# A change to a kernel

A Trainium2 kernel in raw Bass. Each change is traced through the code before it is run; then its result is given, and at the end why.

## The inputs

From the reference program:

~~~python
kernel_name = 'mk_early_fusion_d1_tok_img768_r4_15b259'
~~~

The reference program's inputs, by name, type and shape:

~~~text
x: float32 [32, 224, 224, 3]
txt: float32 [32, 77, 192]
L0_tok_W: float32 [192, 768]
L0_tok_b: float32 [192]
L0_tok_cls_token: float32 [1, 1, 192]
L0_tok_pos_embed: float32 [1, 197, 192]
L0_attn_Wq: float32 [192, 192]
L0_attn_bq: float32 [192]
L0_attn_Wk: float32 [192, 192]
L0_attn_bk: float32 [192]
L0_attn_Wv: float32 [192, 192]
L0_attn_bv: float32 [192]
L0_attn_Wo: float32 [192, 192]
L0_attn_bo: float32 [192]
L0_ffn_Wsc: float32 [192, 4]
L0_ffn_bsc: float32 [4]
L0_ffn_W1c: float32 [4, 192, 768]
L0_ffn_b1c: float32 [4, 768]
L0_ffn_W2c: float32 [4, 768, 192]
L0_ffn_b2c: float32 [4, 192]
L0_ffn_Wsu: float32 [192, 4]
L0_ffn_bsu: float32 [4]
L0_ffn_W1u: float32 [4, 192, 768]
L0_ffn_b1u: float32 [4, 768]
L0_ffn_W2u: float32 [4, 768, 192]
L0_ffn_b2u: float32 [4, 192]
~~~

## The kernel

This version passes the check below. Parts that the changes do not touch are left out, as marked.

~~~python
from contextlib import ExitStack
import numpy as np
import concourse.bass as bass
from concourse import mybir
F32 = mybir.dt.float32
BF16 = mybir.dt.bfloat16
F32R = mybir.dt.float32r
U32 = mybir.dt.uint32
ALU = mybir.AluOpType
ACT = mybir.ActivationFunctionType
AX = mybir.AxisListType
P = 128
# ... lines 13 to 30 left out
N = B * S
# ... lines 32 to 35 left out
ROWS = 256
CT = (N + NX * (ROWS - 1)) // ROWS
UT = (N - CAP + NX * (ROWS - 1)) // ROWS
FIXED = -(-N // ROWS)
DEPTH = 4
TILES = -(-(CT + UT) // DEPTH) * DEPTH
RN = CT * ROWS
# ... lines 43 to 52 left out
KTH = CT
CONSTS = dict(valid=COLS, ids=COLS, away=COLS, seg=NX * COLS, seg9=NX * UNIT, seg96=NX * FLAT, quarter=4, rank=NX, base=2 * NX,
              kth=KTH, tile=TILES, rows=TILES, lane=1, one=2 * NX)
CWIDTH = sum(CONSTS.values())
# ... lines 57 to 66 left out
def item(lag, t):
    if isinstance(lag, str):
        if HURRIED.get(lag) == t:
# ... lines 70 to 73 left out
def ordinals(uses):
    table = {}
    for t in range(TURNS):
        for use, lag in FINAL.get(t, uses) if uses is STEADY else uses:
# ... lines 78 to 88 left out
class Routed:
    def __init__(self, sb):
# ... lines 91 to 95 left out
        self.before = sb("before", [P, P])
# ... lines 97 to 115 left out
        self.srow = sb("srow", [P, CT - FIXED], U32)
# ... lines 117 to 151 left out
def staged_by(n):
    return sum(16 * (GROUP if m % GROUP < GROUP - 1 else GROUP + 3) for m in range(n % 2, n + 1, 2))
# ... lines 154 to 181 left out
def attention(nc, block, sem, H, A, K, rows_d, sorted_d, list_d, out):
    ctx = ExitStack()
    with ctx:
# ... lines 185 to 281 left out
        later = ((w_o, "w_o"), (w_r, "w_r"), (K.before, "before"), (K.consts, "rconsts"))
# ... lines 283 to 390 left out
        def _(pe):
# ... lines 392 to 492 left out
            def rank(u):
# ... lines 494 to 496 left out
                pe.matmul(g[:, 0:n], K.before[:], mine, start=True, stop=True)
# ... lines 498 to 712 left out
        def _(pool):
# ... lines 714 to 744 left out
            def send(t, k):
                n = staging(t)
                if n is not None:
                    send_staged(pool, K, H, sorted_d, n, k)
            for t in map(Turn, range(TURNS)):
# ... lines 750 to 761 left out
                send(t.t, 0)
                if t.at is not None:
                    causal(t.at, 0)
                send(t.t, 1)
# ... lines 766 to 771 left out
                send(t.t, 2)
# ... lines 773 to 1016 left out
                        dve.wait_ge(g_filled[bank("X2t", g - 1)], nth("X2t", g - 1))
                    dve.wait_ge(rstd_ready[LN2T], g + 1)
                    scale(LN2T, 0, xn2t[:], ht[g % 4][:]).then_inc(xn2t_ready, 1)
                if t.mid is not None:
                    b = t.mid
                    dve.wait_ge(r_filled, RND["T", b] + 1)
                    rows = slice(0, JG * SLOT)
                    dve.tensor_reduce(nm[rows, 36:40], R[rows, :, 0:S], AX.X, ALU.max, negate=True).then_inc(r_emptied, 1)
                    x = nm[:, 0:36].rearrange("p (h r) -> p h r", r=3)
                    dve.wait_ge(r_emptied, 4 * b + 3)
                    dve.wait_ge(capped_read, JG * b + JG)
                    dve.tensor_tensor(x[:, :, 2], x[:, :, 1], x[:, :, 2], ALU.min).then_inc(nmax_ready, 1)
                if t.hurried and t.tail[12] == NG - 2:
                    position(t.tail[12])
                if t.tail[10] is not None:
                    g = take("RTt", t.tail[10])
                    emptied("RTt", t.tail[10], dve.tensor_copy(by_token[:, UNIT * t.tail[10] + UNIT - 1, :], g[:, 0:NE]))
                if t.tail[7] is not None:
                    if t.tail[7]:
                        dve.wait_ge(g_filled[bank("ATt", t.tail[7] - 1)], nth("ATt", t.tail[7] - 1))
                    divide("UTt", t.tail[7], 2, attt[:])
                if t.end is not None:
                    g = take("RT", t.end)
                    c = UNIT * (t.end // 4) + 2 * (t.end % 4)
                    emptied("RT", t.end, dve.tensor_copy(by_token[:, c:c + 2, :].rearrange("p c e -> p (c e)"), g[:, 0:2 * NE]))
                if t.tail[10] is not None:
                    dve.wait_ge(g_emptied[bank("RTt", t.tail[10])], nth("RTt", t.tail[10]))
                    if t.hurried:
                        dve.wait_ge(g_emptied[bank("RT", t.end)], nth("RT", t.end))
                    soften(t.tail[10])
                if t.tail[11] is not None:
                    choose(t.tail[11])
                if t.tail[12] is not None and not (t.hurried and t.tail[12] == NG - 2):
                    position(t.tail[12])
                if t.tail[12] == NG - 1:
                    pads()
                if t.t == 4 * (NG - 3) + 13:
                    early_tiles()
                if t.tail[0] is not None:
                    g = t.tail[0]
                    if g:
                        dve.wait_ge(rrt_ready, g)
                    rotate("QKt", g, 2, ropeAt[:], ropeBt[:])
                g = (t.t + 1) // 4
                if t.t % 4 == 3 and g < NG:
                    aggr(LN1T, 1, norm_tail(g))
                    scale_tail(g)
class Tile:
    def __init__(self, quad, i):
        self.quad, self.i, self.n, self.par = quad, i, quad * DEPTH + i, i % 2
        self.number = self.n if isinstance(quad, int) else None
        self.opens = self.number is None or self.number == 0
        self.closes = self.number is None or self.number == STATIC - 1
    def before(self, k):
        return Tile(self.quad, self.i - k) if self.i >= k else Tile(self.quad - 1, self.i - k + DEPTH)
    def next(self):
        return Tile(self.quad + (self.i + 1) // DEPTH, (self.i + 1) % DEPTH)
    def at_least(self, n):
        return self.number is None or self.number >= n
    def sorted(self):
        return self.number is not None and self.number < FIXED
    def both(self):
        return self.number is not None and FIXED <= self.number < CT
    def gathers(self):
        return (self.quad - len(range(self.i, FIXED, DEPTH))) * 32 + 32
    def lists(self):
        return (self.quad - len(range(self.i, FIXED, DEPTH))) * 16 + 16
    def based(self):
        return self.at_least(FIXED)
    def bases(self):
        return (self.quad - len(range(self.i, FIXED, DEPTH))) * 32 + 32
UNITS = GROUP * (NG - 1)
AHEAD = 3
# ... lines 1090 to 1099 stand in the diff
    for n in range(STATIC):
        body(Tile(n // DEPTH, n % DEPTH))
    finish(Tile(STATIC // DEPTH - 1, DEPTH - 1))
    last = load_last(eng)
    with eng.Fori(STATIC // DEPTH, TILES // DEPTH) as quad:
        with eng.If(quad < last + 1):
            for i in range(DEPTH):
                body(Tile(quad, i))
                finish(Tile(quad, i))
        with eng.Else():
            eng.nop()
def experts(nc, block, sem, H, A, K, rows_d, sorted_d, list_d, out):
    ctx = ExitStack()
    with ctx:
        def sb(name, shape, dt=F32):
            return ctx.enter_context(nc.sbuf_tensor(name, shape, dt))
        def ps(name):
            return ctx.enter_context(nc.psum_tensor(name, [P, 512], F32))
        def sems(name, n=DEPTH):
            return [sem(f"{name}{i}") for i in range(n)]
        C, eye, OH, key = K.c, K.ident, K.OH, K.key
        T = sb("T", [P, NX])
        cand = sb("cand", [P, NX])
        step = sb("step", [P, 1])
        gain = sb("gain", [P, NX])
        part = sb("part", [P, NX])
        need = sb("need", [P, NX])
        flag = sb("flag", [P, NX, COLS])
        tie = sb("tie", [P, NX, COLS])
        tie96 = sb("tie96", [P, NX, FLAT])
        run96 = sb("run96", [P, NX, FLAT])
        rk96 = sb("rk96", [P, NX, FLAT])
        mine96 = sb("mine96", [P, NX, NG, 4])
        run_ = sb("run", [P, NX, COLS])
        rk = sb("rk", [P, NX, COLS])
        posf = sb("posf", [P, COLS])
        drop = sb("drop", [P, COLS])
        wrow, lrow, counts, first = K.wrow, K.lrow, K.counts, K.first
        past = sb("late_past", [P, TILES - EARLY, 2 * NX - 1])
        moved = sb("late_moved", [P, TILES - EARLY, 2 * NX - 1])
        tex = sb("late_tex", [P, TILES - EARLY])
        rowf = sb("rowf", [P, TILES - FIXED])
        last_quad = sb("last_quad", [1, 1], U32)
        end_f = sb("end_f", [1, 1])
        quads_f = sb("quads_f", [1, TILES // DEPTH])
        turns_f = sb("turns_f", [1, CT + 1 - FIXED])
        turns = sb("turns", [1, CT + 1 - FIXED], U32)
        warm = sb("warm", [P, 1])
        L = sb("L", [P, TILES * 4])
        gid = [sb(f"gid{i}", [P, 2], U32) for i in range(2 * DEPTH)]
        sid = [sb(f"sid{i}", [P, 2], U32) for i in range(DEPTH)]
        W = [sb(f"W{i}", [P, WCOLS]) for i in range(DEPTH)]
        X = [sb(f"X{i}", [P, 2, RW]) for i in range(DEPTH)]
        late = [sb(f"late_X{i}", [P, 2, RW]) for i in range(DEPTH)]
        base = [sb(f"base_rows{i}", [P, 2, D]) for i in range(DEPTH)]
        XH = [sb(f"XH{i}", [P, 2 * ROWS], F32R) for i in range(2)]
        XL = [sb(f"XL{i}", [P, ROWS], F32R) for i in range(2)]
        Wh = [sb(f"Wh{i}", [P, 2 * FF], F32R) for i in range(2)]
        Wl = [sb(f"Wl{i}", [P, 2 * FF], F32R) for i in range(2)]
        Gl = [sb(f"Gl{i}", [P, FC, ROWS]) for i in range(2)]
        Yb = [sb(f"Yb{i}", [P, 2, D]) for i in range(DEPTH)]
        Y = [sb(f"Y{i}", [P, 2, D]) for i in range(DEPTH)]
        xt_ps, in_col, of_col = (ps(f"{x}_ps") for x in ("xt", "in_col", "of_col"))
        y_ps = [ps(f"y_ps{i}") for i in range(2)]
        h_ps = [ps(f"h_ps{i}") for i in range(3)]
        cnt_ps = in_col[:, 448:448 + NX]
        v = sem("v_steps")
        part_ready, counted = sem("part_ready"), sem("counted")
        ranks_in, ranks_out = sem("ranks_in"), sem("ranks_out")
        placed, ranked = sem("placed"), sem("ranked")
        cleared = sem("cleared")
        sorted_out, spread_out, merged = H.sorted_out, sem("spread_out"), sem("merged")
        list_in = sems("list_in")
        w_in, w2_in = sems("w_in"), sems("w2_in")
        gid_ready, sid_ready = sem("gid_ready"), sem("sid_ready")
        x_in, sorted_in = sems("rows_in"), sems("sorted_in")
        both_in = sems("both_in", CT - FIXED)
        base_in = sems("base_in")
        xt_filled, xh_ready, xt_ready = sem("xt_filled"), sem("xh_ready"), sem("xt_ready")
        wh_ready, wl_ready = sem("wh_ready"), sem("wl_ready")
        h_filled, g_ready = sem("h_filled"), sem("g_ready")
        y_filled, yb_ready, y_ready = sem("y_filled"), sem("yb_ready"), sem("y_ready")
        y_out = sems("y_out")
        apart = {e: sem(f"apart_{i}") for i, e in enumerate((nc.sync.engine, nc.gpsimd.engine))}
        def wait_apart(eng, semaphore, value):
            eng.wait_ge(semaphore, value)
            if not isinstance(value, int):
                eng.sem_inc(apart[eng.engine], 1)
        out_rows = out.rearrange("b s d -> (b s) d")
        all_rows = rows_d.rearrange("b s d -> (b s) d")
        def load_last(eng):
            if eng is not nc.vector:
                eng.wait_ge(placed, 1)
            return eng.value_load(last_quad[0:1, 0:1], min_val=STATIC // DEPTH - 1, max_val=TILES // DEPTH - 1)
        def rows(t):
            return late[t.i] if t.at_least(FIXED) else X[t.i]
        def halves(w, half):
            return w[:, 0:2 * FF].rearrange("p (c h f) -> p c h f", c=2, h=2)[:, :, half, :]
        @block.sync
        def _(sp):
            def load_w(t):
                row = sp.value_load(wrow[0:1, bass.ds(t.n, 1)], min_val=0, max_val=(2 * NX - 1) * P)
                sp.dma_start(W[t.i][:, 0:W2O], A["experts"][bass.ds(row, P), 0:W2O]).then_inc(w_in[t.i], 16)
                if t.sorted():
                    load_sorted(t)
                sp.dma_start(W[t.i][:, W2O:WCOLS], A["experts"][bass.ds(row, P), W2O:WCOLS]).then_inc(w2_in[t.i], 16)
            def load_sorted(t):
                if t.number == 0:
                    for half in range(2):
                        sp.wait_ge(sorted_out[half], 16 * GROUP * len(range(half, GROUP * (NG - 2), 2)))
                if t.number >= DEPTH:
                    sp.wait_ge(sid_ready, t.n - (DEPTH - 1))
                row = sp.value_load(lrow[0:1, bass.ds(t.n, 1)], min_val=0, max_val=NX * RN - ROWS)
                sp.dma_start(X[t.i][:], sorted_d[bass.ds(row, ROWS), :].rearrange("(p k) c -> p k c", k=2)).then_inc(sorted_in[t.i], 16)
            def load_both(n):
                row = sp.value_load(K.srow[0:1, n:n + 1], min_val=0, max_val=NX * RN)
                sp.dma_start(late[(FIXED + n) % DEPTH][:], sorted_d[bass.ds(row, ROWS), :].rearrange("(p k) c -> p k c", k=2)).then_inc(both_in[n], 16)
            def load_list(t):
                if t.at_least(FIXED + DEPTH):
                    wait_apart(sp, list_in[t.i], t.lists() - 16)
                row = sp.value_load(lrow[0:1, bass.ds(t.n, 1)], min_val=0, max_val=NX * RN)
                sp.dma_start(L[:, bass.ds(t.n * 4, 4)], list_d[bass.ds(row, ROWS), :].rearrange("(p k) c -> p (k c)", k=2)).then_inc(list_in[t.i], 16)
            def body(t):
                if t.number == 0:
                    for i in range(DEPTH):
                        load_w(Tile(0, i))
                    for n in (UNITS, UNITS + 1):
                        load_stage(sp, K, H, rows_d, n)
                if t.number == 1:
                    load_stage(sp, K, H, rows_d, UNITS + 2)
                if t.at_least(DEPTH):
                    if t.number == EARLY:
                        sp.wait_ge(placed, 1)
                        for half in range(2):
                            sp.wait_ge(sorted_out[half], 16 * GROUP * len(range(half, GROUP * NG, 2)))
                        sp.wait_ge(H.pads_out, 16 * 2 * NX)
                    if t.number is None:
                        load_list(t)
                    if t.at_least(FIXED + DEPTH):
                        wait_apart(sp, yb_ready, t.n - (DEPTH - 1))
# ... lines 1240 to 1249 stand in the diff
        @block.gpsimd
        def _(pool):
            for n in (UNITS, UNITS + 1):
                prepare(pool, K, H, n)
            for k in range(GROUP):
                send_staged(pool, K, H, sorted_d, UNITS, k)
            pool.sem_inc(gid_ready, FIXED)
            def list_ids(t):
                return L[:, bass.ds(t.n * 4, 4)].rearrange("p (k c) -> p k c", c=2)[:, :, 1]
            def list_scales(t):
                return L[:, bass.ds(t.n * 4, 4)].rearrange("p (k c) -> p k c", c=2)[:, :, 0]
            def gids(t):
                return gid[t.i if t.number is None else t.number % (2 * DEPTH)]
            def target(t):
                return gids(t) if t.at_least(CT) else sid[t.i]
            def cast(t):
                if t.number is None:
                    wait_apart(pool, y_out[t.i], t.quad * 32)
                elif t.number >= FIXED + 2 * DEPTH:
                    pool.wait_ge(x_in[t.i], Tile(t.quad - 2, t.i).gathers())
                wait_apart(pool, list_in[t.i], t.lists())
                pool.tensor_copy(gids(t)[:], list_ids(t)).then_inc(gid_ready, 1)
            def gather(t):
                if t.at_least(FIXED + DEPTH):
                    wait_apart(pool, xt_filled, t.n - (DEPTH - 1))
                if t.both():
                    pool.wait_ge(both_in[t.number - FIXED], 16)
                wait_apart(pool, gid_ready, t.n + 1)
                for k in range(2):
                    pool.indirect_dma_start(late[t.i][:, k, 0:RC], None, all_rows, bass.IndirectOffsetOnAxis(gids(t)[:, k:k + 1], 0),
                                            bounds_check=N - 1, oob_is_err=False).then_inc(x_in[t.i], 16)
            def number(t):
                if t.at_least(DEPTH):
                    wait_apart(pool, y_out[t.i], t.quad * 32)
                if t.sorted():
                    pool.wait_ge(sorted_in[t.i], t.quad * 16 + 16)
                x = rows(t)
                ids = x[:, :, RC + 1] if t.sorted() or t.both() else list_ids(t)
                if t.both():
                    pool.tensor_tensor(x[:, :, RC], x[:, :, RC], list_scales(t), ALU.add).then_inc(merged, 1)
                    pool.tensor_tensor(x[:, :, RC + 1], x[:, :, RC + 1], list_ids(t), ALU.add).then_inc(merged, 1)
                    pool.wait_ge(merged, 3 * (t.number - FIXED) + 2)
                    pool.tensor_scalar(x[:, :, RC + 1], x[:, :, RC + 1], -NOWHERE, None, ALU.add).then_inc(merged, 1)
                    pool.wait_ge(merged, 3 * (t.number - FIXED) + 3)
                pool.tensor_copy(sid[t.i][:], ids).then_inc(sid_ready, 1)
            def fetch(t):
                if t.number is not None and t.number <= CT:
                    if t.number == FIXED:
                        pool.wait_ge(placed, 1)
                        pool.wait_ge(cleared, DEPTH)
                    turned = pool.value_load(turns[0:1, t.number - FIXED:t.number - FIXED + 1], min_val=0, max_val=32)
                    for n in range(t.number - DEPTH, t.number):
                        wait_apart(pool, y_out[n % DEPTH], turned + n // DEPTH * 32)
                if t.at_least(CT):
                    wait_apart(pool, gid_ready, t.n + 1)
                else:
                    number(t)
                    wait_apart(pool, sid_ready, t.n + 1)
                if t.at_least(FIXED + DEPTH):
                    wait_apart(pool, y_ready, t.n - (DEPTH - 1))
                for k in range(2):
                    pool.indirect_dma_start(base[t.i][:, k, :], None, out_rows, bass.IndirectOffsetOnAxis(target(t)[:, k:k + 1], 0),
                                            bounds_check=N - 1, oob_is_err=False).then_inc(base_in[t.i], 16)
            def send(t):
                wait_apart(pool, y_ready, t.n + 1)
                if not t.based():
                    wait_apart(pool, sid_ready, t.n + 1)
                for k in range(2):
                    pool.indirect_dma_start(out_rows, bass.IndirectOffsetOnAxis(target(t)[:, k:k + 1], 0), Y[t.i][:, k, :],
                                            None, bounds_check=N - 1, oob_is_err=False).then_inc(y_out[t.i], 16)
            def body(t):
                if t.number == 1:
                    for k in range(GROUP):
                        send_staged(pool, K, H, sorted_d, UNITS + 1, k)
                if t.number == 2:
                    prepare(pool, K, H, UNITS + 2)
                if t.number == 3:
                    for k in range(GROUP):
                        send_staged(pool, K, H, sorted_d, UNITS + 2, k)
                if t.number is not None and DEPTH <= t.number < DEPTH + NX:
                    if t.number == DEPTH:
                        pool.wait_ge(H.pos_ready, NG + 2)
                    for half in range(2):
                        send_pad(pool, K, sorted_d, half, t.number - DEPTH, H.pads_out)
                if t.number == DEPTH:
                    for x in base:
                        pool.memset(x[:], 0.0).then_inc(cleared, 1)
                if t.number is None:
                    cast(t)
# ... lines 1339 to 1371 stand in the diff
                        send_ids(pool, K, list_d, 1, c, spread_out)
            def finish(t):
                if t.number is not None:
                    send(t.before(1))
                send(t)
                if t.number is None:
                    wait_apart(pool, y_out[t.i], t.quad * 32 + 32)
            tiles(pool, body, load_last, finish)
            for e in y_out:
                pool.wait_ge(e, STATIC // DEPTH * 32)
        @block.tensor
        def _(pe):
            def turn(t):
                if t.sorted():
                    pe.wait_ge(sorted_in[t.i], t.quad * 16 + 16)
                else:
                    pe.wait_ge(x_in[t.i], t.gathers())
                if t.at_least(1):
                    pe.wait_ge(xt_ready, t.n)
                x = rows(t)
                for k in range(2):
                    pe.transpose(xt_ps[:, k * P:(k + 1) * P], x[:, k, 0:P], eye[:])
                    mm = pe.transpose(xt_ps[:, ROWS + k * P:ROWS + (k + 1) * P], x[:, k, D - P:D], eye[:])
                mm.then_inc(xt_filled, 1)
            def up(t):
                for f in range(FC):
                    if f == 0 or f == FC // 2:
                        pe.wait_ge(wl_ready, t.n * 2 + 1 + f // (FC // 2))
                    if f == 0:
                        pe.wait_ge(xt_ready, t.n + 1)
                    if not (t.number == 0 and f < 3):
                        pe.wait_ge(g_ready, t.n * FC + (f - 2))
                    a, b = slice(f * P, (f + 1) * P), slice(FF + f * P, FF + (f + 1) * P)
                    xa, xl, xb = XH[t.par][:, 0:ROWS], XL[t.par][:], XH[t.par][:, ROWS:2 * ROWS]
                    products = ((Wh, a, xa), (Wh, a, xl), (Wl, a, xa), (Wh, b, xb), (Wl, b, xb))
                    for k, (w, cols, x) in enumerate(products):
                        mm = pe.matmul(h_ps[f % 3][:, 0:ROWS], w[t.par][:, cols], x, start=(k == 0), stop=(k == len(products) - 1))
                    mm.then_inc(h_filled, 1)
            def down(t, k):
                if k == 0:
                    pe.wait_ge(g_ready, t.n * FC + FC)
                    pe.wait_ge(w2_in[t.i], t.quad * 16 + 16)
                    if t.at_least(2):
                        pe.wait_ge(yb_ready, t.n - 1)
                for f in range(FC):
                    mm = pe.matmul(y_ps[t.par][:, k * D:(k + 1) * D], Gl[t.par][:, f, k * P:(k + 1) * P],
                                   W[t.i][:, W2O + f * D:W2O + (f + 1) * D], start=(f == 0), stop=(f == FC - 1))
                if k == 1:
                    mm.then_inc(y_filled, 1)
            def ranks(k, src, n):
                pe.wait_ge(ranks_in, k + 1)
                pe.matmul(in_col[:, 0:n], K.before[:], src, start=True, stop=True)
                pe.matmul(of_col[:, 0:n], K.ones[:], src, start=True, stop=True).then_inc(ranks_out, 1)
            def count(n):
                pe.wait_ge(part_ready, n + 1)
                pe.matmul(cnt_ps, K.ones[:], part[:], start=True, stop=True).then_inc(counted, 1)
            def body(t):
                searching = t.number is not None and t.number < SEARCH
                if t.opens:
                    turn(t)
                up(t)
                if searching:
                    count(LEAD + TESTS * t.n)
                if t.number == PLACE:
                    ranks(1, OH[:, 1].rearrange("p e c -> p (e c)"), NX * COLS)
                if not t.closes:
                    turn(t.next())
                if not t.opens:
                    down(t.before(1), 0)
                if searching:
                    count(LEAD + TESTS * t.n + 1)
                if not t.opens:
                    down(t.before(1), 1)
# ... lines 1445 to 1488 left out
        def _(dve):
# ... lines 1490 to 1539 left out
            def add_rest(t):
                if t.at_least(DEPTH):
                    dve.wait_ge(y_out[t.i], t.quad * 32)
                if t.based():
                    dve.wait_ge(base_in[t.i], t.bases())
                dve.wait_ge(yb_ready, t.n + 1)
                x = rows(t)
                for k in range(2):
                    rest = base[t.i][:, k, :] if t.based() else x[:, k, DX:RC]
                    by = x[:, k, RC:RC + 1] if t.sorted() or t.both() else L[:, bass.ds(t.n * 4 + 2 * k, 1)]
                    ins = dve.scalar_tensor_tensor(Y[t.i][:, k, :], Yb[t.i][:, k, :], by, rest, ALU.mult, ALU.add)
                ins.then_inc(y_ready, 1)
            def finish(t):
                if t.number is not None:
                    add_rest(t.before(1))
                add_bias(t)
                add_rest(t)
# ... lines 1557 to 1571 left out
                done(dve.tensor_tensor(tails96(tie96[:]), tail(tie[:]), quarter, ALU.mult))
                dve.sem_inc(ranks_in, 1)
            def drops():
                dve.wait_ge(counted, LEAD + TESTS * SEARCH + 1)
                dve.wait_ge(ranks_out, 1)
                done(dve.tensor_scalar(need[:], cnt_ps, -1.0, float(CAP), ALU.mult, ALU.add))
                n = NX * FLAT
                done(dve.tensor_tensor_scan(flat(run96[:]), C["seg96"], of_col[:, 0:n], 0.0, ALU.mult, ALU.add))
                done(dve.tensor_tensor(flat(rk96[:]), flat(run96[:]), of_col[:, 0:n], ALU.subtract))
                done(dve.tensor_tensor(flat(rk96[:]), flat(rk96[:]), in_col[:, 0:n], ALU.add))
                dve.tensor_copy(full(rk[:]), full96(rk96[:]))
                m = mine96[:].rearrange("p e g q -> p (e g) q")
                done(dve.tensor_tensor(m, tails96(rk96[:]), quarter, ALU.mult))
                done(dve.tensor_reduce(whole(rk[:])[:, :, 8], m, AX.X, ALU.add))
                done(dve.tensor_tensor(rk[:], rk[:], by_e(need[:]), ALU.is_ge))
                done(dve.tensor_tensor(rk[:], rk[:], tie[:], ALU.mult))
                done(dve.tensor_tensor(flag[:], key[:], by_e(T[:]), ALU.is_lt))
                done(dve.tensor_tensor(flag[:], flag[:], OH[:, 0], ALU.mult))
                done(dve.tensor_tensor(flag[:], flag[:], rk[:], ALU.add))
                done(dve.tensor_reduce(drop[:], over_e(flag[:]), AX.X, ALU.add))
                done(dve.tensor_tensor(OH[:, 1], OH[:, 1], by_c(drop[:]), ALU.mult))
                dve.sem_inc(ranks_in, 1)
            def unique_rows():
                dve.wait_ge(ranks_out, 2)
                n = NX * COLS
                done(dve.tensor_tensor_scan(flat(run_[:]), C["seg"], of_col[:, 0:n], 0.0, ALU.mult, ALU.add))
                done(dve.tensor_tensor(flat(rk[:]), flat(run_[:]), of_col[:, 0:n], ALU.subtract))
                done(dve.tensor_tensor(flat(rk[:]), flat(rk[:]), in_col[:, 0:n], ALU.add))
                done(dve.tensor_tensor(rk[:], rk[:], by_e(C["base"][:, NX:2 * NX]), ALU.add))
                done(dve.tensor_tensor(rk[:], rk[:], OH[:, 1], ALU.mult))
                done(dve.tensor_reduce(posf[:], over_e(rk[:]), AX.X, ALU.add))
                done(dve.tensor_scalar(drop[:], drop[:], -AWAY, AWAY, ALU.mult, ALU.add))
                done(dve.tensor_tensor(K.pos[:, 1, :], posf[:], drop[:], ALU.add))
                dve.sem_inc(ranked, 1)
            def unique_tiles():
                done(dve.tensor_tensor(counts[:, 0:NX], K.cnt[:], C["base"][:, 0:NX], ALU.subtract))
                done(dve.tensor_copy(counts[:, NX:2 * NX], run_[:, :, COLS - 1]))
                table(2 * NX, EARLY, TILES)
                done(dve.tensor_tensor(rowf[:], tex[:, FIXED - EARLY:TILES - EARLY], C["rows"][:, FIXED - EARLY:TILES - EARLY], ALU.add))
                done(dve.tensor_scalar(lrow[:, FIXED:TILES], rowf[:], float(ROWS - NX * RN), 0.0, ALU.add, ALU.max))
                done(dve.tensor_scalar(K.srow[:], rowf[:, 0:CT - FIXED], float(NX * RN), None, ALU.min))
                done(dve.tensor_tensor(turns_f[:], C["tile"][0:1, FIXED - EARLY:CT + 1 - EARLY],
                                       first[0:1, NX - 1:NX].broadcast_to([1, CT + 1 - FIXED]), ALU.is_equal))
                done(dve.tensor_scalar(turns[:], turns_f[:], 32.0, None, ALU.mult))
                quads = C["tile"][0:1, 0:TILES:DEPTH]
                done(dve.tensor_scalar(first[0:1, 2 * NX - 1:2 * NX], first[0:1, 2 * NX - 1:2 * NX], float(EARLY), None, ALU.add))
                done(dve.tensor_tensor(quads_f[:], quads, first[0:1, 2 * NX - 1:2 * NX].broadcast_to([1, TILES // DEPTH]), ALU.is_lt))
                done(dve.tensor_reduce(end_f[:], quads_f[:], AX.X, ALU.add))
                done(dve.tensor_scalar(last_quad[:, 0:1], end_f[:], float(STATIC // DEPTH), -1.0, ALU.max, ALU.add))
                dve.sem_inc(placed, 1)
            def body(t):
                searching = t.number is not None and t.number < SEARCH
                if t.opens:
                    split(t, 0)
                    split(t, 1)
                    turned(t)
                if t.number is not None and 0 < t.number <= SEARCH:
                    take(LEAD + TESTS * t.n - 1)
                if searching:
                    test()
                if not t.closes:
                    split(t.next(), 0)
                if searching:
                    take(LEAD + TESTS * t.n)
                    test()
                if not t.closes:
                    turned(t.next())
                if searching:
                    take(LEAD + TESTS * t.n + 1)
                    test()
                if not t.closes:
                    split(t.next(), 1)
                if not t.opens:
# ... lines 1645 to 1655 stand in the diff
                    drops()
                if t.number == PLACE:
                    unique_rows()
                if t.number == PLACE + 1:
                    unique_tiles()
            for k in range(LEAD):
                test()
                take(k)
            tiles(dve, body, load_last, finish)
def build(nc, A, out):
    ctx = ExitStack()
    with ctx:
        K = Routed(lambda name, shape, dt=F32: ctx.enter_context(nc.sbuf_tensor(name, shape, dt)))
        sem = lambda name: ctx.enter_context(nc.semaphore(name))
        H = Handed(sem)
        rows_d = nc.dram_tensor("rows_d", [B, S, RC], F32).ap()
        sorted_d = nc.dram_tensor("sorted_d", [NX * RN + ROWS, RW], F32).ap()
        list_d = nc.dram_tensor("list_d", [ROWS + NX * RN, 2], F32).ap()
        block = ctx.enter_context(nc.Block())
        attention(nc, block, sem, H, A, K, rows_d, sorted_d, list_d, out)
        experts(nc, block, sem, H, A, K, rows_d, sorted_d, list_d, out)
    return nc
IN_NAMES = ["xT", "txt", "ident", "masks", "tmask", "cosw", "sinw", "base", "biasb", "w_emb", "w_qkv", "w_o", "w_r", "rconsts", "before", "experts"]
def layout(I):
    a = {k: np.asarray(v) for k, v in I.items()}
    side, pp = 14, 16
    x = a["x"].reshape(B, side, pp, side, pp, 3).transpose(0, 5, 2, 4, 1, 3).reshape(B, EC, P, NPATCH)
    xT = np.zeros((B, P, EC, NPATCH + 1), np.float32)
    xT[:, :, :, 1:] = x.transpose(0, 2, 1, 3)
    o = {"xT": xT, "txt": a["txt"]}
    o["ident"] = np.eye(P, dtype=np.float32)
    i = np.arange(P)
    o["masks"] = np.where(i[None, :] > i[:, None], BIG, 0.0).astype(np.float32)
    o["tmask"] = np.where(i[None, :TL] > i[:, None] % SLOT, BIG, 0.0).astype(np.float32)
    inv = (1.0 / np.float32(10000.0) ** (np.arange(D // 2, dtype=np.float32) * np.float32(2.0) / np.float32(D))).astype(np.float32)
    ang = (np.concatenate([np.arange(2 * P), 2 * P + np.arange(P) % SLOT]).astype(np.float32)[:, None] * inv[None, :]).astype(np.float32)
    cos = np.repeat(np.cos(ang).astype(np.float32), 2, 1)
    sin = np.repeat(np.sin(ang).astype(np.float32), 2, 1) * np.tile(np.float32([-1, 1]), D // 2)
    tiles = lambda t: np.ascontiguousarray(np.tile(t, (1, 2)).reshape(3, P, 2 * D).transpose(1, 0, 2)).astype(np.float32)
    o["cosw"], o["sinw"] = tiles(cos), tiles(sin)
    pos = np.zeros((2 * P, D), np.float32)
    pos[:NPATCH + 1] = a["L0_tok_pos_embed"][0]
    bias = np.tile(a["L0_tok_b"], (2 * P, 1))
    bias[0] = a["L0_tok_cls_token"][0, 0]
    o["base"] = np.ascontiguousarray(pos.reshape(2, P, D).transpose(1, 0, 2))
    o["biasb"] = np.ascontiguousarray(bias.reshape(2, P, D).transpose(1, 0, 2))
    o["w_emb"] = np.ascontiguousarray(a["L0_tok_W"].T.reshape(EC, P, D).transpose(1, 0, 2))
    def chunks(w, bias):
        c = np.zeros((P, 2, w.shape[1]), np.float32)
        c[:KC, 0], c[:KC, 1], c[KC, 0] = w[:KC], w[KC:], bias
        return c
    o["w_qkv"] = chunks(np.concatenate([a[f"L0_attn_W{k}"] for k in "qkv"], 1), np.concatenate([a[f"L0_attn_b{k}"] for k in "qkv"]))
    o["w_o"] = chunks(a["L0_attn_Wo"], a["L0_attn_bo"])
    o["w_r"] = chunks(np.concatenate([a["L0_ffn_Wsc"], a["L0_ffn_Wsu"]], 1), np.concatenate([a["L0_ffn_bsc"], a["L0_ffn_bsu"]]))
    lane, col = np.arange(P)[:, None], np.arange(COLS)[None, :]
    u, at = col // UNIT, col % UNIT
    tail = at == UNIT - 1
    valid = ~tail | (lane % SLOT < TL)
    ids = np.where(tail, (4 * u + lane // SLOT) * S + 2 * P + lane % SLOT, (4 * u + at // 2) * S + at % 2 * P + lane)
    c = dict(valid=valid, ids=np.where(valid, ids, 0), away=np.where(valid, 0.0, AWAY), seg=np.tile(col > 0, (P, NX)),
             seg9=np.tile(np.arange(UNIT) > 0, (P, NX)), seg96=np.tile(np.arange(FLAT) > 0, (P, NX)),
             quarter=lane // SLOT == np.arange(4)[None, :], rank=np.tile(NX - np.arange(NX), (P, 1)),
             base=np.tile(np.concatenate([RN * np.arange(NX), ROWS + RN * np.arange(NX)]), (P, 1)), kth=np.tile(ROWS * np.arange(KTH), (P, 1)),
             tile=np.tile(np.arange(TILES), (P, 1)), rows=np.tile(ROWS * np.arange(TILES), (P, 1)), lane=lane, one=np.ones((P, 2 * NX)))
    o["rconsts"] = np.concatenate([c[k].astype(np.float32) for k in CONSTS], 1)
    o["before"] = (lane < np.arange(P)[None, :]).astype(np.float32)
    w = np.zeros((2, NX, P, WCOLS), np.float32)
    for i, kind in enumerate("cu"):
        w1 = a[f"L0_ffn_W1{kind}"]
        w[i, :, :, W1O:FF] = w1[:, :P]
        w[i, :, :, FF:B1O] = np.concatenate([w1[:, P:], w1[:, P:]], 1)
        w[i, :, :, W2O:B2O] = a[f"L0_ffn_W2{kind}"].reshape(NX, FC, P, D).transpose(0, 2, 1, 3).reshape(NX, P, FC * D)
# ... lines 1728 to 1743 left out
~~~

## The check

Each version is built for the chip and then run in the instruction-level simulator with its race detector on. The run must end, and the outputs must be finite and agree with the reference within bounds. A version can fail by a data race, a semaphore race, a deadlock, NaN or inf, wrong values, a read of memory that it has not written, or a refusal by the build. The simulator fills memory that was never written with NaN and refuses most reads of bytes that still belong to an earlier tile. The race detector takes semaphore waits and drains, with what follows from them, as order. Queue order serves between TensorE's matmuls and transposes, except in the row-tile case below; on another engine it does not order a compute instruction's write after an earlier compute instruction's read, whatever the distance. It also counts as data races, when nothing orders them, two engines on one PSUM bank and 32-partition quadrant, reads included; two matmuls from different row tiles of one tiling mode into one bank and quadrant; and two Pool instructions in which different Q7 cores both read or both write the same 16 partitions, the cores being counted from each operand's start partition. A wait on an engine's compute instruction covers its earlier compute instructions. Most reads of SBUF or PSUM bytes last written under another tensor's name are refused, padding included.

## Change 1, to the kernel above

~~~diff
--- before.py
+++ after.py
@@ -1090,10 +1090,11 @@
 STATIC = (-(-CT // DEPTH) + 1) * DEPTH
 LEAD, SEARCH, TESTS = 4, 8, 3
 TIES, DROPS, PLACE = SEARCH, SEARCH + 1, SEARCH + 3
-SPREAD = PLACE + 1
-BEFORE = [sum(4 if n < SPREAD + 12 else 3 for n in range(SPREAD, t)) for t in range(FIXED - 2)]
+SPREAD, SPREAD_END = PLACE + 1, FIXED - 1
+BEFORE = [sum(4 if (n - SPREAD) % 4 == 0 else 3 for n in range(SPREAD, t)) for t in range(SPREAD_END + 1)]
 assert (FIXED, CT, STATIC) == (35, 38, 44)
 assert LEAD + SEARCH * TESTS >= 27 and BEFORE[-1] >= COLS
+GATHERED = {SPREAD_END: (FIXED, FIXED + 1), FIXED: (FIXED + 2, FIXED + 3)} | {n: (n + 3,) for n in range(FIXED + 1, STATIC - 3)}
 def static(n):
     return Tile(n // DEPTH, n % DEPTH)
 def tiles(eng, body, load_last, finish):
@@ -1240,10 +1241,12 @@
                     else:
                         sp.wait_ge(y_ready, t.n - (DEPTH - 1))
                     load_w(t)
-                    if t.number == FIXED - AHEAD:
+                    if t.number == SPREAD_END:
                         sp.wait_ge(spread_out, 16 * COLS)
-                    if t.number is not None and FIXED <= t.number + AHEAD < STATIC:
-                        load_list(Tile((t.number + AHEAD) // DEPTH, (t.number + AHEAD) % DEPTH))
+                        for n in range(FIXED, SPREAD_END + AHEAD):
+                            load_list(static(n))
+                    if t.number is not None and SPREAD_END <= t.number < STATIC - AHEAD:
+                        load_list(static(t.number + AHEAD))
                     if EARLY + 2 <= t.n < EARLY + 2 + CT - FIXED if t.number is not None else False:
                         load_both(t.number - EARLY - 2)
             tiles(sp, body, load_last, lambda t: None)
@@ -1339,33 +1342,27 @@
                     gather(t)
                     fetch(t)
                 else:
-                    if 3 <= t.number < FIXED + 3:
+                    if 3 <= t.number < FIXED + 1:
                         send(t.before(3))
-                    if t.number == FIXED + 2:
+                    for n in GATHERED.get(t.number, ()):
+                        cast(static(n))
+                        gather(static(n))
+                    if t.number == FIXED + 1:
+                        send(static(FIXED - 2))
+                        number(static(FIXED - 1))
+                        send(static(FIXED - 1))
                         fetch(static(FIXED))
-                    if FIXED - 2 <= t.number <= CT + 2:
-                        gather(static(t.number + 2))
-                    if FIXED - 3 <= t.number <= CT + 2:
-                        cast(static(t.number + 3))
-                    if t.number in (CT, CT + 1):
-                        send(static(t.number - 3))
-                        fetch(static(t.number - 2))
-                    if t.number == CT + 2:
-                        gather(static(CT + 5))
-                        send(static(CT - 1))
-                        for n in range(CT, CT + 4):
-                            fetch(static(n))
-                    if t.number == CT + 4:
-                        send(static(CT))
-                        send(static(CT + 1))
-                        fetch(static(CT + 4))
-                        fetch(static(CT + 5))
-                    if t.number == CT + 5:
-                        send(static(CT + 2))
-                        send(static(CT + 3))
-                if t.number is not None and 2 <= t.n < FIXED + 2:
+                    if FIXED + 2 <= t.number <= CT + 1:
+                        send(static(t.number - 2))
+                        fetch(static(t.number - 1))
+                    if CT + 2 <= t.number < STATIC:
+                        fetch(static(t.number - 1))
+                        if t.number == STATIC - 1:
+                            fetch(t)
+                        send(static(t.number - 2))
+                if t.number is not None and 2 <= t.n < FIXED + 1:
                     number(t.before(2))
-                if t.number is not None and SPREAD <= t.number < FIXED - 3:
+                if t.number is not None and SPREAD <= t.number < SPREAD_END:
                     if t.number == SPREAD:
                         pool.wait_ge(ranked, 1)
                     for c in range(min(BEFORE[t.number], COLS), min(BEFORE[t.number + 1], COLS)):
@@ -1645,11 +1642,8 @@
                     add_bias(t.before(1))
                     if not t.before(1).based():
                         add_rest(t.before(1))
-                    if t.number in (FIXED + 1, CT, CT + 2):
-                        add_rest(static({FIXED + 1: FIXED, CT: CT - 2, CT + 2: CT - 1}[t.number]))
-                    if t.number in (CT + 4, CT + 5):
-                        add_rest(static(2 * t.number - CT - 8))
-                        add_rest(static(2 * t.number - CT - 7))
+                    if t.number is not None and t.number >= FIXED + 2:
+                        add_rest(t.before(2))
                 if t.number == TIES:
                     ties()
                 if t.number == DROPS:
~~~

### Trace

1. Hunks in diff order.
 - Constants: `SPREAD_END = FIXED - 1` = 34, a new `BEFORE` of 35 entries, and the new dict `GATHERED`.
 - SP body: the `spread_out` wait and first `load_list` calls move from tile 32 to tile 34 (`L`, `list_in`).
 - Pool body: new order of `send`, `cast`, `gather`, `number`, `fetch` for tiles 32 to 43 (`late`, `gid`, `sid`, `base`, `x_in`, `base_in`, `y_out`, `sid_ready`). The spread ends at body 33.
 - DVE body: `add_rest(t.before(2))` from tile 37 on (`Y`, `y_ready`).

2. Spread counts. `BEFORE[34]` sums n = 12..33, 22 terms, of which six (12, 16, 20, 24, 28, 32) are 4 and sixteen are 3, giving 24 + 48 = 72. The old sum to 31 was 12*4 + 8*3 = 72, so `assert ... BEFORE[-1] >= COLS` sees the same number. The last body, 33, indexes `BEFORE[34]`, in range. The `min(..., COLS)` calls partition 0..COLS, so `spread_out` still reaches `16 * COLS`.

3. SP lists. Body 34 loads 35, 36, then `load_list(static(37))`; bodies 35..40 load 38..43. Each tile is loaded once. Tile 39 waits `list_in[3]` >= 32 - 16 = 16 and 43 waits >= 32, both met by earlier loads of that slot. Can the wait at 34 hang? It needs Pool bodies through 33. Pool 33 needs send(30) (`y_ready` >= 31, DVE body 31) and number(31) (`sorted_in[3]` >= 128, loaded by SP body 31). No cycle. `load_w(34)` is issued before that wait, so PE's weights are not held back.

4. `GATHERED` is {34: (35, 36), 35: (37, 38), 36: 39, 37: 40, 38: 41, 39: 42, 40: 43}. Casts run 35..43 in order, after `pool.sem_inc(gid_ready, FIXED)`, so `gid_ready` >= t.n + 1 names the right cast. PE needs turn(35) in body 34, turn(36) in 35, up to turn(43) in 42. The gathers come at Pool 34, 34, 35, 35, 36, 37, 38, 39, 40, never later than the PE body that uses them.

5. Do the gathers deadlock at their own waits? gather(39) at Pool 36 waits `xt_filled` >= 36, which is turn(35) in PE body 34. gather(40) wants 37 (PE 35), gather(43) at Pool 40 wants 40 (PE 38). Lists 38 and 39 come from SP 35 and 36, which wait `y_ready` >= 32 and 33. The both tiles 35, 36, 37 are gathered at 34, 34, 35 against 33, 34, 35 before, so no `both_in` is wanted earlier. SP's body numbers for `load_both` rest on `EARLY`, whose value is left out.

6. gather(39) now precedes number(35), which edits `late[3]`. Does it destroy data? The gather writes `late[t.i][:, k, 0:RC]`; number(35) and add_rest(35) touch columns RC and RC + 1. The bytes are disjoint. Of columns 0:RC of tile 35, turn(35) reads `0:P` and `D - P:D`, covered by `xt_filled`. The same holds for 40 with 36 and 41 with 37.

7. gather(38) moves from body 36 to 35 and fills `late[2]`, which tiles 35, 36 and 37 (slots 3, 0, 1) do not use. Rows skipped by the bounds check need earlier contents; no printed line fills that slot and the diff alters no filler. If it is filled in left-out lines, the ordering there is not visible. `gid` slots for 38..43 are 6, 7, 0, 1, 2, 3; only 43 meets 35's slot, and cast(43) waits `x_in[3]` >= 32, gather(35). Targets of 35..37 are `sid`, so nothing else reads that gid.

8. Pool order. Bodies 3..35 send 0..32 and bodies 2..35 number 0..33. Body 36: send(33), number(34), send(34), fetch(35), which includes number(35). Bodies 37..39: send(35), fetch(36); send(36), fetch(37); send(37), fetch(38). Bodies 40..43: fetch(39), send(38); fetch(40), send(39); fetch(41), send(40); fetch(42), fetch(43), send(41). `finish` sends 42 and 43. All tiles occur once, in order, so `sid_ready` counts hold.

9. `sid` reuse: number(34) waits `y_out[2]` >= 256 (tiles 2..30, send(30) at body 33); number(35) `y_out[3]` >= 256 (send(31) at 34); number(36) `y_out[0]` >= 288 (send(32) at 35); number(37) `y_out[1]` >= 288 (send(33) at 36). All were issued earlier.

10. Out-row ordering. With `turned` 32, fetch(35) wants 256, 288, 288, 288 for tiles 31..34, all sent before it; this is why send(33) and send(34) stand above it. fetch(36) wants `y_out[3]` >= 288, send(35), issued just before; fetch(37) and fetch(38) likewise. With `turned` 0 the waits are 32 lower and already held. fetch(39) onward carries no such wait and can overlap send(38): after the turn at one of tiles 35..38, the tiles are one kind with unique rows, and all sends of the other kind were awaited at the turn. No conflicting row remains.

11. Could two sends on one `y_out` slot fill each other's count? The Trainium skill's DMA page warns about two DMAs in flight sharing a semaphore. number(t) or add_rest(t) waits `y_out[t.i]` >= quad * 32 before send(t), since send waits `y_ready`. The two halves of one tile share 32 and every wait asks for the whole pair. `base_in` is similar: fetch(t) from 39 waits `y_ready` >= t.n - 3, after DVE consumed the earlier pair. That wait also covers overwriting `base`.

12. DVE: body 35 does add_rest(34); bodies 37..43 do 35..41; `finish` does 42 and 43. No gap, so `y_ready` counts match. Deadlock check: add_rest(35) at DVE 37 needs fetch(35), Pool 36, which needs `y_ready` >= 35, DVE 35. Pool 37's send(35) needs DVE 37, then fetch(36) feeds DVE 38. Pool 39's send(37) needs DVE 39, whose earlier split(40) needs gather(40), done at Pool 37. fetch(43) at Pool 43 needs `y_ready` >= 40, DVE 41, which needs fetch(39) at Pool 40. `finish` needs fetch(42) and fetch(43), both issued before send(41). No cycle.

13. Same-engine hazards on DVE. add_rest(35) reads `Yb[3]`; add_bias(39) overwrites it in body 40. In body 39 add_rest(37) waits `yb_ready` >= 38, add_bias(37), issued in body 38 after add_rest(35). A wait covers earlier instructions, so the read is ordered. The same two-body argument holds for 36..39. `Y[t.i]` rewriting waits for `y_out`: add_rest(43) needs 320, send(39) at Pool 41; add_rest(41) needs send(37) at 39.

14. `L` and merged columns. add_rest for 38 on reads `L`; its `base_in` wait follows Pool's fetch, which follows cast's `list_in` wait. For 35..37 the scale column written by Pool is covered by the `sid_ready` wait before fetch. SP's weight overwrite at 38 waits `y_ready` >= 35 (DVE 35) and from 39 `yb_ready`, so W is free.

15. Handover to the dynamic loop: cast(44) waits `y_out[0]` >= 352, send(40) complete, before rewriting `gid[0]`, which tile 40 used. All static sends precede it.

16. No fault follows from the printed lines. The riskiest new access is gather(39) into `late[3]` before number(35) and add_rest(35); the column range `0:RC` and the `xt_filled` wait close it. Next is fetch(35) against the sends of 33 and 34, closed by the `turned` waits with both sends issued above. The remaining doubt is the unseen filling of `late[2]`. The forecast is a pass.

Verdict before the run: it passes the check (chance of passing: 82 in 100).

### Result

The version passed the check. It also gave the right result on a Trainium2 chip.

## Why change 1 passed

A near version deadlocked:

~~~text
DeadlockException: Deadlock detected!
simulate(): machine quiescent with 8 timeline(s) still parked — deadlock:
  Core 0: PL waits for an instruction of its own.
  The program has branches, so an instruction said to be still to come may never run.
  Core 0: PL is stuck at I-16684 (RegisterMove, just before kernel.py:1321): sid_ready (Sem197) is 34 and must be >= 35. PL I-16718 (TensorCopy, kernel.py:1297) would add 1, but comes 17 instructions after this wait, on the same engine; 3 more instructions would add to it.
[cut]
~~~

From that version to this one:

~~~diff
--- before.py
+++ after.py
@@ -1350,4 +1350,5 @@
                     if t.number == FIXED + 1:
                         send(static(FIXED - 2))
+                        number(static(FIXED - 1))
                         send(static(FIXED - 1))
                         fetch(static(FIXED))
@@ -1360,5 +1361,5 @@
                             fetch(t)
                         send(static(t.number - 2))
-                if t.number is not None and 2 <= t.n < FIXED + 2:
+                if t.number is not None and 2 <= t.n < FIXED + 1:
                     number(t.before(2))
                 if t.number is not None and SPREAD <= t.number < SPREAD_END:
~~~

The place most easily broken is Pool body 36. The `turned` waits in `fetch(static(FIXED))` can require the sends of tiles 33 and 34, so both now stand above that fetch. For tile 34, `not t.based()` is true, so `send` runs `wait_apart(pool, sid_ready, t.n + 1)`, a wait for 35.

Bodies 2 to 35 number tiles 0 to 33, which gives 34 increments. `number(static(FIXED - 1))` above `send(static(FIXED - 1))` supplies the 35th, and `t.n < FIXED + 1` stops body 36 from numbering tile 34 again.

The near version lacked that call and left `number(t.before(2))` at the end of body 36, below the send. Its message fits exactly: PL holds `sid_ready` at 34, needs 35, and the next adder is on PL itself, 17 instructions later. That adder, I-16718, is likely the copy of `number(35)` inside the fetch; the three further adders would be those of tiles 36, 37 and 34.

The deciding rule comes from code and message together: a Pool wait cannot be met by an increment later in Pool's own program order.

The trace in hindsight. The forecast was right. Step 8 decides it: it lists body 36 as "send(33), number(34), send(34), fetch(35)", the order the near version broke. It closes `sid_ready` only by "counts hold", without setting the wait for 35 against the 34 numbered tiles, and step 12's deadlock search omits this own-engine wait. Step 10 gives the reason the sends stand above the fetch.

Step 5 rested on the omitted value of `EARLY`, step 7 on unseen filling of `late[2]`. The result settles both as far as the check's run goes, and the chip run gave the right result.

To carry over. When sends on one engine's queue are hoisted above a fetch, list every semaphore each send waits on and confirm that the same engine's increments for it, here the `number` copy for `sid_ready`, are hoisted above it too and happen once per tile.
